# A change to a kernel

A Trainium2 kernel in raw Bass for eight cores. Each change is traced through the code before it is run; then its result is given, and at the end why.

## The inputs

From the reference program:

~~~python
kernel_name = 'mk_conv_seq_d4_conv_nchw16_3e5210'
~~~

The reference program's inputs, by name, type and shape, before any split over the cores:

~~~text
x: float32 [8, 16, 512, 512]
L0_conv_w1: float32 [16, 16, 3, 3]
L0_conv_b1: float32 [16]
L0_conv_w2: float32 [16, 16, 3, 3]
L0_conv_b2: float32 [16]
L1_conv_w1: float32 [16, 16, 3, 3]
L1_conv_b1: float32 [16]
L1_conv_w2: float32 [16, 16, 3, 3]
L1_conv_b2: float32 [16]
L2_conv_w1: float32 [16, 16, 3, 3]
L2_conv_b1: float32 [16]
L2_conv_w2: float32 [16, 16, 3, 3]
L2_conv_b2: float32 [16]
L3_conv_W1: float32 [1, 32]
L3_conv_b1: float32 [32]
L3_conv_W2: float32 [32, 16]
L3_conv_b2: float32 [16]
L3_conv_c: float32 []
L3_conv_L_multiplier: float32 []
L3_conv_init_L: float32 []
~~~

## The kernel

This version passes the check below.

~~~python
from contextlib import ExitStack
import numpy as np
import concourse.bass as bass
from concourse import mybir
ALU = mybir.AluOpType
ACT = mybir.ActivationFunctionType
F32 = mybir.dt.float32
CORES = 8
P = 128
IMAGES, CH, ROWS, COLS = 8, 16, 512, 512
Q = 32
HALF = 64
STEPS = 32
CONVS = 6
HIDDEN = 32
EPS = 1e-6
WIDTH = COLS + 2
TILES = 4
TURNED = (0, 0, 1, 1, 0, 0, 1)
NEAR = (3, 3, 3, 2, 2, 3)
FAR = (5, 3, 4, 2, 4, 3)
SUMS = 4
ORING = 2
KEPT = (None, 0, 0, 1, 1, 2)
LAG = 3.0
X_LAG = 1.3
def order():
    done, ended, jobs, now = [0] * CONVS, {}, [], 0.0
    while len(jobs) < CONVS * STEPS:
        best = None
        for c in range(CONVS):
            k, L = done[c], c + 1
            if k == STEPS or (c and done[c - 1] <= min(k + 1, STEPS - 1)):
                continue
            if L < CONVS and (k >= done[L] + NEAR[L] or k >= done[L] + FAR[L]):
                continue
            if L < CONVS and L % 2 == 0 and k >= done[L + 1] + FAR[L]:
                continue
            if c == 0 and k >= done[1] + FAR[0]:
                continue
            ready = ended[c - 1, min(k + 1, STEPS - 1)] + LAG if c else X_LAG * k
            if best is None or (max(ready, now), -c) < best[:2]:
                best = (max(ready, now), -c, c, k)
        start, _, c, k = best
        now = start + (1.33 if c == CONVS - 1 else 1.0)
        ended[c, k] = now
        done[c] += 1
        jobs.append((c, k))
    return jobs
JOBS = order()
WARMING = 4
REACH = 256 + 4 * (STEPS - 1) + 2
TABLE = REACH + COLS
SMALL = (("conv_bias", CONVS), ("w1", 1), ("b1", 1), ("out_bias", 1), ("scalars", 3))
LARGE = (("row_index", TILES * STEPS), ("w2", Q), ("distance", TABLE))
def parity(L, f):
    return (f + TURNED[L]) % 2
def seam(c, k, h, f):
    L, t = c + 1, parity(c + 1, f)
    if (h, f // 2) == (0, 0):
        first = 4 * k + 2 * t - 6 + L
        return first == -1 if L % 2 else first in (-2, 0)
    return L == CONVS and (h, f // 2, k, t) == (1, 1, STEPS - 1, 1)
def conv_kernel(nc, x, weights, small, large, out):
    with ExitStack() as ctx:
        def sb(name, shape, dt=F32):
            return ctx.enter_context(nc.sbuf_tensor(name, shape, dt))
        def sem(name):
            return ctx.enter_context(nc.semaphore(name))
        w_sb = sb("w_sb", [P, CONVS, 2, 2, 3, Q])
        small_sb = sb("small_sb", [P, sum(n for _, n in SMALL)])
        large_sb = sb("large_sb", [P, sum(n for _, n in LARGE)])
        parts = {}
        for held, names in ((small_sb, SMALL), (large_sb, LARGE)):
            at = 0
            for name, n in names:
                parts[name] = held[:, at:at + n]
                at += n
        bias_sb, w1, b1, out_bias, scalars = (parts[n] for n, _ in SMALL)
        row_sb, w2, dist_sb = (parts[n] for n, _ in LARGE)
        nears = [sb(f"near{L}", [P, NEAR[L], 2, WIDTH]) for L in range(CONVS)]
        fars = [sb(f"far{L}", [P, FAR[L], 2, WIDTH]) for L in range(CONVS)]
        kept = sb("kept", [P, 3, 2, WIDTH])
        out_tile = sb("out_tile", [P, ORING, 2, COLS])
        hidden = sb("hidden", [P, TILES, COLS])
        magnitude = sb("magnitude", [P, 4])
        final_bias = sb("final_bias", [P, 1])
        zeros = sb("zeros", [P, COLS])
        ps = ctx.enter_context(nc.psum_tensor("ps", [P, 8, COLS], F32))
        small_in, large_in = sem("small_in"), sem("large_in")
        weights_in = [sem(f"weights_in{c}") for c in range(CONVS)]
        x_near_in = [sem(f"x_near_in{i}") for i in range(NEAR[0])]
        x_far_in = [sem(f"x_far_in{i}") for i in range(FAR[0])]
        zeros_made, padded = sem("zeros_made"), sem("padded")
        prep_v, prep_a = sem("prep_v"), sem("prep_a")
        final_bias_made = sem("final_bias_made")
        hidden_made, hidden_read = sem("hidden_made"), sem("hidden_read")
        conv_done = [sem(f"conv_done{c}") for c in range(CONVS)]
        near_made = [None] + [sem(f"near_made{L}") for L in range(1, CONVS + 1)]
        far_made = [None] + [sem(f"far_made{L}") for L in range(1, CONVS)]
        next_made = [None] + [sem(f"next_made{L}") for L in range(1, CONVS)]
        kept_in = [None] + [sem(f"kept_in{L}") for L in range(1, CONVS)]
        out_stored = [sem(f"out_stored{i}") for i in range(ORING)]
        block = ctx.enter_context(nc.Block())
        def half(h):
            return slice(HALF * h, HALF * (h + 1))
        def quad(q):
            return slice(Q * q, Q * (q + 1))
        def near(L, k):
            return nears[L][:, k % NEAR[L], :, :]
        def far(L, k):
            return fars[L][:, k % FAR[L], :, :]
        def sums(j):
            at = 2 * (j % SUMS)
            return ps[:, at:at + 2, :]
        @block.sync
        def _(sp):
            def load_near(k):
                sp.dma_start(near(0, k)[:, :, 1:COLS + 1], x[k, 0]).then_inc(x_near_in[k % NEAR[0]], 16)
            def load_far(k):
                sp.dma_start(far(0, k)[:, :, 1:COLS + 1], x[k, 1]).then_inc(x_far_in[k % FAR[0]], 16)
            def keep(L):
                src, dst = near(L, 0), kept[:, KEPT[L], :, :]
                low, high = quad(TURNED[L]), quad(2 + TURNED[L])
                sp.wait_ge(near_made[L], 1)
                if L % 2 == 0:
                    for q in (low, high):
                        other = high if q == low else low
                        sp.dma_start(dst[q, 0, :], src[q, 1, :]).then_inc(kept_in[L], 16)
                        sp.dma_start(dst[q, 1, :], src[other, 0, :]).then_inc(kept_in[L], 16)
                else:
                    sp.dma_start(dst[low, :, :], src[high, :, :]).then_inc(kept_in[L], 16)
                    sp.dma_start(dst[high, 0, :], src[low, 1, :]).then_inc(kept_in[L], 16)
                    sp.dma_start(dst[high, 1, :], src[low, 0, :]).then_inc(kept_in[L], 16)
            load_near(0)
            sp.dma_start(w_sb[:, 0, :, :, :, :], weights[:, 0]).then_inc(weights_in[0], 16)
            load_far(0)
            sp.dma_start(small_sb[:, :], small).then_inc(small_in, 16)
            load_near(1)
            load_far(1)
            sp.dma_start(w_sb[:, 1, :, :, :, :], weights[:, 1]).then_inc(weights_in[1], 16)
            load_near(2)
            load_far(2)
            for c in range(2, CONVS):
                sp.dma_start(w_sb[:, c, :, :, :, :], weights[:, c]).then_inc(weights_in[c], 16)
            load_far(3)
            sp.dma_start(large_sb[:, :], large).then_inc(large_in, 16)
            load_far(4)
            sp.wait_ge(padded, 1)
            for c, k in JOBS:
                L = c + 1
                if c == 0 and k + NEAR[0] < STEPS:
                    sp.wait_ge(conv_done[0], k + 1)
                    load_near(k + NEAR[0])
                if L < CONVS and k == 0:
                    keep(L)
                if c == 1 and k + FAR[0] < STEPS:
                    sp.wait_ge(conv_done[0], k + 1)
                    sp.wait_ge(near_made[2], k + 1)
                    load_far(k + FAR[0])
                if L == CONVS:
                    sp.wait_ge(near_made[L], k + 1)
                    sp.dma_start(out[k], out_tile[:, k % ORING, :, :]).then_inc(out_stored[k % ORING], 16)
            for i in range(ORING):
                sp.wait_ge(out_stored[i], 16 * (STEPS // ORING))
        @block.tensor
        def _(pe):
            def position(k, to):
                pe.wait_ge(hidden_made, k + 1)
                for f in range(TILES):
                    for h in range(2):
                        mm = pe.matmul(to[quad(f), h, :], w2[half(h), :], hidden[half(h), f, :],
                                       start=True, stop=False)
                mm.then_inc(hidden_read, 1)
            def wait_near(c, k):
                if c == 0:
                    pe.wait_ge(x_near_in[k % NEAR[0]], 16 * (k // NEAR[0] + 1))
                else:
                    pe.wait_ge(near_made[c], k + 1)
            def wait_far(c, k):
                if c == 0:
                    pe.wait_ge(x_far_in[k % FAR[0]], 16 * (k // FAR[0] + 1))
                else:
                    pe.wait_ge(next_made[c], k + 1)
            def conv(j, c, k):
                to, L = sums(j), c + 1
                if k == 0:
                    pe.wait_ge(weights_in[c], 16)
                if j >= SUMS:
                    before, at = JOBS[j - SUMS]
                    pe.wait_ge(near_made[before + 1], at + 1)
                    if before % 2 == 0:
                        pe.wait_ge(far_made[before + 1], at + 1)
                if L == CONVS:
                    position(k, to)
                for shift in range(3):
                    for t in range(2):
                        if shift == 0 and t == 0:
                            wait_near(c, k)
                        if shift == 0 and t == 1:
                            wait_far(c, k)
                        src = far(c, k) if t else near(c, k)
                        for f in range(TILES):
                            if parity(L, f) != t:
                                continue
                            for h in range(2):
                                w = w_sb[half(h), c, t, 1 if seam(c, k, h, f) else 0, shift, :]
                                mm = pe.matmul(to[quad(f), h, :], w, src[half(h), f // 2, shift:shift + COLS],
                                               start=(shift == 0 and L < CONVS), stop=(shift == 2))
                mm.then_inc(conv_done[c], 1)
            pe.wait_ge(zeros_made, 1)
            for _ in range(WARMING):
                for f in range(TILES):
                    for h in range(2):
                        pe.matmul(ps[quad(f), 6 + h, :], zeros[half(h), 0:Q], zeros[half(h), :], start=True, stop=True)
            pe.wait_ge(padded, 1)
            for j, (c, k) in enumerate(JOBS):
                conv(j, c, k)
        @block.gpsimd
        def _(pool):
            def hand_on(L, k):
                pool.wait_ge(far_made[L], k + 1)
                if k < STEPS - 1:
                    pool.wait_ge(near_made[L], k + 2)
                    src = near(L, k + 1)
                else:
                    pool.wait_ge(kept_in[L], 48 if L % 2 else 64)
                    src = kept[:, KEPT[L], :, :]
                for q in (quad(TURNED[L]), quad(2 + TURNED[L])):
                    made = nc.gpsimd.tensor_copy(out=far(L, k)[q, :, 1:COLS + 1], in_=src[q, :, 1:COLS + 1])
                made.then_inc(next_made[L], 1)
            for L in range(CONVS):
                nc.gpsimd.memset(nears[L][:, :, :, 0:WIDTH:WIDTH - 1], 0.0)
                last = nc.gpsimd.memset(fars[L][:, :, :, 0:WIDTH:WIDTH - 1], 0.0)
            last.then_inc(padded, 1)
            pool.wait_ge(padded, 1)
            for c, k in JOBS:
                if c < CONVS - 1 and k > 0:
                    hand_on(c + 1, k - 1)
                if c < CONVS - 1 and k == STEPS - 1:
                    hand_on(c + 1, k)
        @block.scalar
        def _(act):
            def prepare():
                act.wait_ge(prep_v, 5)
                nc.scalar.activation(dist_sb, dist_sb, ACT.Ln, bias=1.0).then_inc(prep_a, 1)
                nc.scalar.activation(row_sb, row_sb, ACT.Ln, bias=1.0).then_inc(prep_a, 1)
            def hidden_rows(k):
                if k == 0:
                    act.wait_ge(prep_v, 8)
                    act.wait_ge(prep_a, 2)
                else:
                    act.wait_ge(hidden_read, k)
                for f in range(TILES):
                    row = 256 * (f // 2) + 4 * k + 2 * parity(CONVS, f)
                    width = COLS if k == 0 else min(COLS, row + P + 2)
                    at, which = REACH - row, f * STEPS + k
                    made = nc.scalar.activation(hidden[:, f, 0:width], dist_sb[:, at:at + width], ACT.Relu,
                                                bias=b1, scale=row_sb[:, which:which + 1])
                made.then_inc(hidden_made, 1)
            def relu_level(j, c, k):
                L = c + 1
                act.wait_ge(conv_done[c], k + 1)
                if k >= NEAR[L]:
                    act.wait_ge(conv_done[L], k - NEAR[L] + 1)
                if k == NEAR[L]:
                    act.wait_ge(kept_in[L], 48)
                nc.scalar.activation(near(L, k)[:, :, 1:COLS + 1], sums(j), ACT.Relu,
                                     bias=bias_sb[:, c:c + 1]).then_inc(near_made[L], 1)
                if k >= FAR[L]:
                    act.wait_ge(conv_done[L], k - FAR[L] + 1)
                nc.scalar.activation(far(L, k)[:, :, 1:COLS + 1], sums(j), ACT.Relu,
                                     bias=bias_sb[:, c:c + 1]).then_inc(far_made[L], 1)
            act.wait_ge(zeros_made, 1)
            nc.scalar.activation(magnitude[:, 3:4], zeros[:, 0:1], ACT.Ln, bias=1.0)
            act.wait_ge(small_in, 16)
            act.wait_ge(padded, 1)
            for j, (c, k) in enumerate(JOBS):
                if c % 2 == 0:
                    relu_level(j, c, k)
                if c == 2 and k == 0:
                    prepare()
                if c == 4 and k == 0:
                    hidden_rows(0)
                if c == 5 and k + 1 < STEPS:
                    hidden_rows(k + 1)
        @block.vector
        def _(dve):
            def prepare():
                dve.wait_ge(large_in, 16)
                product, abs_c, threshold = magnitude[:, 0:1], magnitude[:, 1:2], magnitude[:, 2:3]
                nc.vector.tensor_tensor(product, scalars[:, 1:2], scalars[:, 2:3], ALU.mult).then_inc(prep_v, 1)
                nc.vector.scalar_tensor_tensor(out=abs_c, in0=scalars[:, 0:1], scalar=-1.0, in1=scalars[:, 0:1],
                                               op0=ALU.mult, op1=ALU.max).then_inc(prep_v, 1)
                dve.wait_ge(prep_v, 2)
                nc.vector.scalar_tensor_tensor(out=threshold, in0=product, scalar=-1.0, in1=product,
                                               op0=ALU.mult, op1=ALU.max).then_inc(prep_v, 1)
                nc.vector.tensor_scalar(dist_sb, dist_sb, abs_c, None, ALU.mult).then_inc(prep_v, 1)
                dve.wait_ge(prep_v, 3)
                nc.vector.tensor_scalar(row_sb, row_sb, threshold, abs_c, ALU.max, ALU.mult).then_inc(prep_v, 1)
            def prepare_rows():
                dve.wait_ge(prep_a, 2)
                nc.vector.tensor_scalar(row_sb, row_sb, EPS, None, ALU.add).then_inc(prep_v, 1)
                dve.wait_ge(prep_v, 6)
                nc.vector.reciprocal(row_sb, row_sb).then_inc(prep_v, 1)
                dve.wait_ge(prep_v, 7)
                nc.vector.tensor_scalar(row_sb, row_sb, w1, None, ALU.mult).then_inc(prep_v, 1)
            def residual_level(j, c, k):
                L = c + 1
                dve.wait_ge(conv_done[c], k + 1)
                if L == 2:
                    dve.wait_ge(x_far_in[k % FAR[0]], 16 * (k // FAR[0] + 1))
                else:
                    dve.wait_ge(next_made[L - 2], k + 1)
                if L < CONVS:
                    if k >= NEAR[L]:
                        dve.wait_ge(conv_done[L], k - NEAR[L] + 1)
                    if k == NEAR[L]:
                        dve.wait_ge(kept_in[L], 64)
                    if k >= NEAR[L]:
                        dve.wait_ge(far_made[L], k - NEAR[L] + 1)
                elif k >= ORING:
                    dve.wait_ge(out_stored[k % ORING], 16 * (k // ORING))
                to = out_tile[:, k % ORING, :, :] if L == CONVS else near(L, k)[:, :, 1:COLS + 1]
                bias = final_bias[:, 0:1] if L == CONVS else bias_sb[:, c:c + 1]
                nc.vector.scalar_tensor_tensor(out=to, in0=sums(j), scalar=bias,
                                               in1=far(L - 2, k)[:, :, 1:COLS + 1], op0=ALU.add,
                                               op1=ALU.add).then_inc(near_made[L], 1)
                if L < CONVS:
                    if k >= FAR[L]:
                        dve.wait_ge(conv_done[L], k - FAR[L] + 1)
                        dve.wait_ge(near_made[L + 2], k - FAR[L] + 1)
                    dve.wait_ge(near_made[L], k + 1)
                    nc.vector.tensor_copy(out=far(L, k)[:, :, 1:COLS + 1], in_=to).then_inc(far_made[L], 1)
            nc.vector.memset(zeros[:, :], 0.0).then_inc(zeros_made, 1)
            dve.wait_ge(small_in, 16)
            nc.vector.tensor_tensor(final_bias[:, :], bias_sb[:, 5:6], out_bias, ALU.add).then_inc(final_bias_made, 1)
            dve.wait_ge(padded, 1)
            dve.wait_ge(final_bias_made, 1)
            for j, (c, k) in enumerate(JOBS):
                if c % 2:
                    residual_level(j, c, k)
                if c == 2 and k == 0:
                    prepare()
                if c == 3 and k == 0:
                    prepare_rows()
def tiles_of(w, c):
    w = np.transpose(w, (2, 3, 1, 0))
    L = c + 1
    pairs = np.zeros((2, 2, CH, 2, 2, 3, 2, CH), w.dtype)
    for shift in range(3):
        for pair, row_in, row_out, dy in ((0, 0, 0, 0), (0, 1, 0, 1), (0, 1, 1, 0),
                                          (1, 0, 0, 2), (1, 0, 1, 1), (1, 1, 1, 2)):
            pairs[pair, row_in, :, :, :, shift, row_out, :] = w[dy, shift][:, None, None, :]
    if L % 2:
        pairs[0, 1, :, :, 1, :, 1, :] = 0
        pairs[1, 0, :, :, 1, :, 0, :] = 0
    else:
        begins = (3 - L // 2) % 2
        pairs[0, 0, :, begins, 1, :, 0, :] = 0
        pairs[1, 1, :, 1 - begins, 1, :, 1, :] = 0
    quads = np.empty_like(pairs)
    for t in range(2):
        for pair in range(2):
            quads[(t + pair + TURNED[c]) % 2, :, :, t] = pairs[pair, :, :, t]
    return np.tile(quads.reshape(HALF, 2, 2, 3, Q), (2, 1, 1, 1, 1))
def kernel(**inputs):
    import concourse.bacc as bacc
    from concourse.bass_utils import run_bass_kernel_spmd
    a = {k: np.asarray(v) for k, v in inputs.items()}
    f32 = np.float32
    def tiled(v):
        def pairs(first):
            return np.roll(v, -first, 1).reshape(CH, 2, 2, STEPS, 2, 2, COLS).transpose(3, 1, 4, 5, 0, 2, 6)
        near = pairs(-6)
        far = np.array(near)
        far[:, :, 0] = pairs(-2)[:, :, 0]
        return np.stack([near.reshape(STEPS, P, 2, COLS), far.reshape(STEPS, P, 2, COLS)], 1)
    convs = [(a[f"L{n}_conv_w{i}"], a[f"L{n}_conv_b{i}"]) for n in range(3) for i in (1, 2)]
    w2 = np.zeros((2, 2, HIDDEN, 2, CH), f32)
    for e in range(2):
        w2[:, e, :, e, :] = a["L3_conv_W2"]
    group = P * np.arange(2)[:, None] + np.arange(2)
    distance = np.maximum(REACH + group.reshape(4, 1) - np.arange(TABLE), 0)
    f, k = np.arange(TILES)[:, None], np.arange(STEPS)
    rows = (256 * (f // 2) + 4 * k + 2 * parity(CONVS, f)).reshape(1, -1) + group.reshape(4, 1)
    constants = {
        "conv_bias": np.stack([np.tile(b, 8) for _, b in convs], 1),
        "w1": np.tile(a["L3_conv_W1"].reshape(HIDDEN), 4),
        "b1": np.tile(a["L3_conv_b1"], 4),
        "out_bias": np.tile(a["L3_conv_b2"], 8),
        "scalars": np.tile(np.stack([a["L3_conv_c"], a["L3_conv_L_multiplier"], a["L3_conv_init_L"]]), P),
        "row_index": np.repeat(rows.astype(f32), Q, 0),
        "w2": w2,
        "distance": np.repeat(distance.astype(f32), Q, 0),
    }
    shared = {
        "weights": np.stack([tiles_of(w, c) for c, (w, _) in enumerate(convs)], 1),
        "small": np.concatenate([constants[n].reshape(P, -1) for n, _ in SMALL], 1),
        "large": np.concatenate([constants[n].reshape(P, -1) for n, _ in LARGE], 1),
    }
    shared = {name: np.ascontiguousarray(v) for name, v in shared.items()}
    in_maps = [{"x": tiled(a["x"][n]), **shared} for n in range(CORES)]
    nc = bacc.Bacc("TRN2", target_bir_lowering=False, num_devices=1)
    aps = {name: nc.dram_tensor(name, v.shape, mybir.dt.from_np(v.dtype), kind="ExternalInput").ap()
           for name, v in in_maps[0].items()}
    out = nc.dram_tensor("out", (STEPS, P, 2, COLS), F32, kind="ExternalOutput").ap()
    conv_kernel(nc, out=out, **aps)
    results = run_bass_kernel_spmd(nc, in_maps, core_ids=list(range(CORES))).results
    images = [np.asarray(r["out"]).reshape(STEPS, 2, 2, 2, CH, 2, COLS)[:, :, ::-1 if TURNED[CONVS] else 1]
              .transpose(4, 1, 5, 0, 2, 3, 6).reshape(CH, ROWS, COLS) for r in results]
    return np.stack(images)
~~~

## The check

Each version is built for the chip and then run in the instruction-level simulator with its race detector on. The run must end, and the outputs must be finite and agree with the reference within bounds. A version can fail by a data race, a semaphore race, a deadlock, NaN or inf, wrong values, a read of memory that it has not written, or a refusal by the build. The simulator fills memory that was never written with NaN and refuses most reads of bytes that still belong to an earlier tile.

## Change 1, to the kernel above

~~~diff
--- before.py
+++ after.py
@@ -15,13 +15,15 @@
 HIDDEN = 32
 EPS = 1e-6
 WIDTH = COLS + 2
+PLANE = COLS // 2
 TILES = 4
+SHARED = (0,)
 TURNED = (0, 0, 1, 1, 0, 0, 1)
 NEAR = (3, 3, 3, 2, 2, 3)
-FAR = (5, 3, 4, 2, 4, 3)
-SUMS = 4
-ORING = 2
-KEPT = (None, 0, 0, 1, 1, 2)
+FAR = (5, 3, 4, 2, 5, 3)
+SUMS = 3
+PAIR_SUMS = 2
+ODD, EVEN = (PLANE + 1, 1, PLANE + 2), (0, PLANE + 1, 1)
 LAG = 3.0
 X_LAG = 1.3
 def order():
@@ -42,12 +44,13 @@
             if best is None or (max(ready, now), -c) < best[:2]:
                 best = (max(ready, now), -c, c, k)
         start, _, c, k = best
-        now = start + (1.33 if c == CONVS - 1 else 1.0)
+        now = start + (0.83 if c in SHARED else 1.0) + (0.33 if c == CONVS - 1 else 0.0)
         ended[c, k] = now
         done[c] += 1
         jobs.append((c, k))
     return jobs
 JOBS = order()
+SHARED_TURNS = {job: n for n, job in enumerate(job for job in JOBS if job[0] in SHARED)}
 WARMING = 4
 REACH = 256 + 4 * (STEPS - 1) + 2
 TABLE = REACH + COLS
@@ -67,7 +70,7 @@
             return ctx.enter_context(nc.sbuf_tensor(name, shape, dt))
         def sem(name):
             return ctx.enter_context(nc.semaphore(name))
-        w_sb = sb("w_sb", [P, CONVS, 2, 2, 3, Q])
+        w_sb = [sb(f"w{c}", [P, 5 if c in SHARED else 3, 2, 2, Q]) for c in range(CONVS)]
         small_sb = sb("small_sb", [P, sum(n for _, n in SMALL)])
         large_sb = sb("large_sb", [P, sum(n for _, n in LARGE)])
         parts = {}
@@ -80,12 +83,13 @@
         row_sb, w2, dist_sb = (parts[n] for n, _ in LARGE)
         nears = [sb(f"near{L}", [P, NEAR[L], 2, WIDTH]) for L in range(CONVS)]
         fars = [sb(f"far{L}", [P, FAR[L], 2, WIDTH]) for L in range(CONVS)]
-        kept = sb("kept", [P, 3, 2, WIDTH])
-        out_tile = sb("out_tile", [P, ORING, 2, COLS])
+        near_sums = {L: sb(f"near_sums{L}", [P, PAIR_SUMS, 2, PLANE]) for L in SHARED}
+        far_sums = {L: sb(f"far_sums{L}", [P, PAIR_SUMS, 2, PLANE]) for L in SHARED}
+        shared_sb = sb("shared_sb", [P, 2, 2, PLANE])
         hidden = sb("hidden", [P, TILES, COLS])
         magnitude = sb("magnitude", [P, 4])
         final_bias = sb("final_bias", [P, 1])
-        zeros = sb("zeros", [P, COLS])
+        kept = [None] + [nc.dram_tensor(f"kept{L}", (2, Q, 2, WIDTH), F32, kind="Internal").ap() for L in range(1, CONVS)]
         ps = ctx.enter_context(nc.psum_tensor("ps", [P, 8, COLS], F32))
         small_in, large_in = sem("small_in"), sem("large_in")
         weights_in = [sem(f"weights_in{c}") for c in range(CONVS)]
@@ -99,8 +103,14 @@
         near_made = [None] + [sem(f"near_made{L}") for L in range(1, CONVS + 1)]
         far_made = [None] + [sem(f"far_made{L}") for L in range(1, CONVS)]
         next_made = [None] + [sem(f"next_made{L}") for L in range(1, CONVS)]
+        last_in = [None] + [sem(f"last_in{L}") for L in range(1, CONVS)]
+        weights_made = {c: sem(f"weights_made{c}") for c in SHARED}
+        near_sums_made = {c: sem(f"near_sums_made{c}") for c in SHARED}
+        far_sums_made = {c: sem(f"far_sums_made{c}") for c in SHARED}
+        shared_done, shared_read = sem("shared_done"), sem("shared_read")
+        added = {c: sem(f"added{c}") for c in SHARED}
         kept_in = [None] + [sem(f"kept_in{L}") for L in range(1, CONVS)]
-        out_stored = [sem(f"out_stored{i}") for i in range(ORING)]
+        out_stored = [sem(f"out_stored{i}") for i in range(FAR[4])]
         block = ctx.enter_context(nc.Block())
         def half(h):
             return slice(HALF * h, HALF * (h + 1))
@@ -113,6 +123,8 @@
         def sums(j):
             at = 2 * (j % SUMS)
             return ps[:, at:at + 2, :]
+        def shared(n):
+            return ps[:, 2 * SUMS + n % 2, :].rearrange("p (h n) -> p h n", h=2)
         @block.sync
         def _(sp):
             def load_near(k):
@@ -120,29 +132,33 @@
             def load_far(k):
                 sp.dma_start(far(0, k)[:, :, 1:COLS + 1], x[k, 1]).then_inc(x_far_in[k % FAR[0]], 16)
             def keep(L):
-                src, dst = near(L, 0), kept[:, KEPT[L], :, :]
+                src, dst = near(L, 0), kept[L]
                 low, high = quad(TURNED[L]), quad(2 + TURNED[L])
                 sp.wait_ge(near_made[L], 1)
                 if L % 2 == 0:
-                    for q in (low, high):
-                        other = high if q == low else low
-                        sp.dma_start(dst[q, 0, :], src[q, 1, :]).then_inc(kept_in[L], 16)
-                        sp.dma_start(dst[q, 1, :], src[other, 0, :]).then_inc(kept_in[L], 16)
-                else:
-                    sp.dma_start(dst[low, :, :], src[high, :, :]).then_inc(kept_in[L], 16)
-                    sp.dma_start(dst[high, 0, :], src[low, 1, :]).then_inc(kept_in[L], 16)
-                    sp.dma_start(dst[high, 1, :], src[low, 0, :]).then_inc(kept_in[L], 16)
+                    for i, (q, other) in enumerate(((low, high), (high, low))):
+                        sp.dma_start(dst[i, :, 0, :], src[q, 1, :]).then_inc(kept_in[L], 16)
+                        sp.dma_start(dst[i, :, 1, :], src[other, 0, :]).then_inc(kept_in[L], 16)
+                else:
+                    sp.dma_start(dst[0], src[high, :, :]).then_inc(kept_in[L], 16)
+                    sp.dma_start(dst[1, :, 0, :], src[low, 1, :]).then_inc(kept_in[L], 16)
+                    sp.dma_start(dst[1, :, 1, :], src[low, 0, :]).then_inc(kept_in[L], 16)
+            def complete_last(L):
+                sp.wait_ge(kept_in[L], 48 if L % 2 else 64)
+                sp.wait_ge(far_made[L], STEPS)
+                for i, q in enumerate((quad(TURNED[L]), quad(2 + TURNED[L]))):
+                    sp.dma_start(far(L, STEPS - 1)[q, :, :], kept[L][i]).then_inc(last_in[L], 16)
             load_near(0)
-            sp.dma_start(w_sb[:, 0, :, :, :, :], weights[:, 0]).then_inc(weights_in[0], 16)
+            sp.dma_start(w_sb[0][:, 0:3, :, :, :], weights[:, 0]).then_inc(weights_in[0], 16)
             load_far(0)
             sp.dma_start(small_sb[:, :], small).then_inc(small_in, 16)
             load_near(1)
             load_far(1)
-            sp.dma_start(w_sb[:, 1, :, :, :, :], weights[:, 1]).then_inc(weights_in[1], 16)
+            sp.dma_start(w_sb[1][:, 0:3, :, :, :], weights[:, 1]).then_inc(weights_in[1], 16)
             load_near(2)
             load_far(2)
             for c in range(2, CONVS):
-                sp.dma_start(w_sb[:, c, :, :, :, :], weights[:, c]).then_inc(weights_in[c], 16)
+                sp.dma_start(w_sb[c][:, 0:3, :, :, :], weights[:, c]).then_inc(weights_in[c], 16)
             load_far(3)
             sp.dma_start(large_sb[:, :], large).then_inc(large_in, 16)
             load_far(4)
@@ -151,18 +167,24 @@
                 L = c + 1
                 if c == 0 and k + NEAR[0] < STEPS:
                     sp.wait_ge(conv_done[0], k + 1)
+                    if 0 in SHARED:
+                        sp.wait_ge(near_sums_made[0], k + 1)
                     load_near(k + NEAR[0])
                 if L < CONVS and k == 0:
                     keep(L)
+                if L < CONVS and k == STEPS - 1:
+                    complete_last(L)
                 if c == 1 and k + FAR[0] < STEPS:
                     sp.wait_ge(conv_done[0], k + 1)
                     sp.wait_ge(near_made[2], k + 1)
+                    if 0 in SHARED:
+                        sp.wait_ge(far_sums_made[0], k + 1)
                     load_far(k + FAR[0])
                 if L == CONVS:
                     sp.wait_ge(near_made[L], k + 1)
-                    sp.dma_start(out[k], out_tile[:, k % ORING, :, :]).then_inc(out_stored[k % ORING], 16)
-            for i in range(ORING):
-                sp.wait_ge(out_stored[i], 16 * (STEPS // ORING))
+                    sp.dma_start(out[k], far(4, k)[:, :, 1:COLS + 1]).then_inc(out_stored[k % FAR[4]], 16)
+            for i in range(FAR[4]):
+                sp.wait_ge(out_stored[i], 16 * ((STEPS - 1 - i) // FAR[4] + 1))
         @block.tensor
         def _(pe):
             def position(k, to):
@@ -180,39 +202,71 @@
             def wait_far(c, k):
                 if c == 0:
                     pe.wait_ge(x_far_in[k % FAR[0]], 16 * (k // FAR[0] + 1))
+                elif k == STEPS - 1:
+                    pe.wait_ge(last_in[c], 32)
                 else:
                     pe.wait_ge(next_made[c], k + 1)
+            def wait_banks(j, c, k):
+                if j >= SUMS:
+                    before, at = JOBS[j - SUMS]
+                    if before in SHARED:
+                        pe.wait_ge(added[before], at + 1)
+                    else:
+                        pe.wait_ge(near_made[before + 1], at + 1)
+                        if before % 2 == 0:
+                            pe.wait_ge(far_made[before + 1], at + 1)
+                if c in SHARED and SHARED_TURNS[c, k] >= 2:
+                    pe.wait_ge(shared_read, SHARED_TURNS[c, k] - 1)
+            def columns(c, k):
+                if c not in SHARED:
+                    steps = [(i, ODD[i], 0) for i in range(3)] + [(i, EVEN[i], PLANE) for i in range(3)]
+                    return steps, steps
+                odd, even = [(4, ODD[0], 0), (2, ODD[2], 0)], [(0, EVEN[0], PLANE), (3, EVEN[2], PLANE)]
+                return [None] + odd + even, odd + [None] + even
             def conv(j, c, k):
                 to, L = sums(j), c + 1
                 if k == 0:
                     pe.wait_ge(weights_in[c], 16)
-                if j >= SUMS:
-                    before, at = JOBS[j - SUMS]
-                    pe.wait_ge(near_made[before + 1], at + 1)
-                    if before % 2 == 0:
-                        pe.wait_ge(far_made[before + 1], at + 1)
+                    if c in SHARED:
+                        pe.wait_ge(weights_made[c], 1)
+                wait_banks(j, c, k)
                 if L == CONVS:
                     position(k, to)
-                for shift in range(3):
+                steps = columns(c, k)
+                count, started = len(steps[0]), {(h, f, at): L == CONVS for h in range(2) for f in range(TILES)
+                                                 for at in (0, PLANE)}
+                for n in range(count):
                     for t in range(2):
-                        if shift == 0 and t == 0:
-                            wait_near(c, k)
-                        if shift == 0 and t == 1:
-                            wait_far(c, k)
+                        if n == 0:
+                            (wait_far if t else wait_near)(c, k)
+                        if n == 0 and c in SHARED:
+                            pe.wait_ge(far_sums_made[c] if t else near_sums_made[c], k + 1)
                         src = far(c, k) if t else near(c, k)
                         for f in range(TILES):
                             if parity(L, f) != t:
                                 continue
                             for h in range(2):
-                                w = w_sb[half(h), c, t, 1 if seam(c, k, h, f) else 0, shift, :]
-                                mm = pe.matmul(to[quad(f), h, :], w, src[half(h), f // 2, shift:shift + COLS],
-                                               start=(shift == 0 and L < CONVS), stop=(shift == 2))
+                                end = 1 if seam(c, k, h, f) else 0
+                                if steps[h][n] is None:
+                                    both = (far_sums if t else near_sums)[c][half(h), k % PAIR_SUMS, f // 2, :]
+                                    mm = pe.matmul(shared(SHARED_TURNS[c, k])[quad(f), h, :],
+                                                   w_sb[c][half(h), 1, t, end, :], both, start=True, stop=True)
+                                    last_shared = mm
+                                    continue
+                                i, first, at = steps[h][n]
+                                last = n == count - 1 if L == CONVS else at not in [s[2] for s in steps[h][n + 1:] if s]
+                                mm = pe.matmul(to[quad(f), h, at:at + PLANE], w_sb[c][half(h), i, t, end, :],
+                                               src[half(h), f // 2, first:first + PLANE],
+                                               start=not started[h, f, at], stop=last)
+                                started[h, f, at] = True
+                    if n == 2 and c in SHARED:
+                        last_shared.then_inc(shared_done, 1)
                 mm.then_inc(conv_done[c], 1)
             pe.wait_ge(zeros_made, 1)
             for _ in range(WARMING):
                 for f in range(TILES):
                     for h in range(2):
-                        pe.matmul(ps[quad(f), 6 + h, :], zeros[half(h), 0:Q], zeros[half(h), :], start=True, stop=True)
+                        pe.matmul(ps[quad(f), 6 + h, :], hidden[half(h), 0, 0:Q], hidden[half(h), 0, :], start=True, stop=True)
             pe.wait_ge(padded, 1)
             for j, (c, k) in enumerate(JOBS):
                 conv(j, c, k)
@@ -220,12 +274,8 @@
         def _(pool):
             def hand_on(L, k):
                 pool.wait_ge(far_made[L], k + 1)
-                if k < STEPS - 1:
-                    pool.wait_ge(near_made[L], k + 2)
-                    src = near(L, k + 1)
-                else:
-                    pool.wait_ge(kept_in[L], 48 if L % 2 else 64)
-                    src = kept[:, KEPT[L], :, :]
+                pool.wait_ge(near_made[L], k + 2)
+                src = near(L, k + 1)
                 for q in (quad(TURNED[L]), quad(2 + TURNED[L])):
                     made = nc.gpsimd.tensor_copy(out=far(L, k)[q, :, 1:COLS + 1], in_=src[q, :, 1:COLS + 1])
                 made.then_inc(next_made[L], 1)
@@ -237,8 +287,6 @@
             for c, k in JOBS:
                 if c < CONVS - 1 and k > 0:
                     hand_on(c + 1, k - 1)
-                if c < CONVS - 1 and k == STEPS - 1:
-                    hand_on(c + 1, k)
         @block.scalar
         def _(act):
             def prepare():
@@ -251,28 +299,46 @@
                     act.wait_ge(prep_a, 2)
                 else:
                     act.wait_ge(hidden_read, k)
+                dist, rows = dist_sb.rearrange("p (o n) -> p o n", o=2), hidden.rearrange("p f (o n) -> p f o n", o=2)
                 for f in range(TILES):
                     row = 256 * (f // 2) + 4 * k + 2 * parity(CONVS, f)
-                    width = COLS if k == 0 else min(COLS, row + P + 2)
-                    at, which = REACH - row, f * STEPS + k
-                    made = nc.scalar.activation(hidden[:, f, 0:width], dist_sb[:, at:at + width], ACT.Relu,
+                    width = PLANE if k == 0 else min(PLANE, (row + P + 2) // 2)
+                    at, which = (REACH - row) // 2, f * STEPS + k
+                    made = nc.scalar.activation(rows[:, f, :, 0:width], dist[:, :, at:at + width], ACT.Relu,
                                                 bias=b1, scale=row_sb[:, which:which + 1])
                 made.then_inc(hidden_made, 1)
+            def read_shared(c, k):
+                n = SHARED_TURNS[c, k]
+                act.wait_ge(shared_done, n + 1)
+                if n >= 2:
+                    before, at = list(SHARED_TURNS)[n - 2]
+                    act.wait_ge(added[before], at + 1)
+                nc.scalar.activation(shared_sb[:, n % 2, :, :], shared(n), ACT.Identity,
+                                     bias=bias_sb[:, c:c + 1]).then_inc(shared_read, 1)
             def relu_level(j, c, k):
                 L = c + 1
-                act.wait_ge(conv_done[c], k + 1)
-                if k >= NEAR[L]:
-                    act.wait_ge(conv_done[L], k - NEAR[L] + 1)
-                if k == NEAR[L]:
-                    act.wait_ge(kept_in[L], 48)
-                nc.scalar.activation(near(L, k)[:, :, 1:COLS + 1], sums(j), ACT.Relu,
-                                     bias=bias_sb[:, c:c + 1]).then_inc(near_made[L], 1)
+                to = near(L, k)[:, :, 1:COLS + 1]
+                if c in SHARED:
+                    read_shared(c, k)
+                    act.wait_ge(added[c], k + 1)
+                    nc.scalar.activation(to, to, ACT.Relu).then_inc(near_made[L], 1)
+                    act.wait_ge(near_made[L], k + 1)
+                else:
+                    act.wait_ge(conv_done[c], k + 1)
+                    if k >= NEAR[L]:
+                        act.wait_ge(conv_done[L], k - NEAR[L] + 1)
+                    if k == NEAR[L]:
+                        act.wait_ge(kept_in[L], 48)
+                    nc.scalar.activation(to, sums(j), ACT.Relu, bias=bias_sb[:, c:c + 1]).then_inc(near_made[L], 1)
                 if k >= FAR[L]:
                     act.wait_ge(conv_done[L], k - FAR[L] + 1)
-                nc.scalar.activation(far(L, k)[:, :, 1:COLS + 1], sums(j), ACT.Relu,
-                                     bias=bias_sb[:, c:c + 1]).then_inc(far_made[L], 1)
+                if c in SHARED:
+                    nc.scalar.activation(far(L, k)[:, :, 1:COLS + 1], to, ACT.Copy).then_inc(far_made[L], 1)
+                else:
+                    nc.scalar.activation(far(L, k)[:, :, 1:COLS + 1], sums(j), ACT.Relu,
+                                         bias=bias_sb[:, c:c + 1]).then_inc(far_made[L], 1)
             act.wait_ge(zeros_made, 1)
-            nc.scalar.activation(magnitude[:, 3:4], zeros[:, 0:1], ACT.Ln, bias=1.0)
+            nc.scalar.activation(magnitude[:, 3:4], hidden[:, 0, 0:1], ACT.Ln, bias=1.0)
             act.wait_ge(small_in, 16)
             act.wait_ge(padded, 1)
             for j, (c, k) in enumerate(JOBS):
@@ -305,41 +371,78 @@
                 nc.vector.reciprocal(row_sb, row_sb).then_inc(prep_v, 1)
                 dve.wait_ge(prep_v, 7)
                 nc.vector.tensor_scalar(row_sb, row_sb, w1, None, ALU.mult).then_inc(prep_v, 1)
+            def weight_sums(c):
+                dve.wait_ge(weights_in[c], 16)
+                a_b_c = w_sb[c].rearrange("p i t e n -> p i (t e n)")
+                nc.vector.tensor_tensor(a_b_c[:, 3, :], a_b_c[:, 2, :], a_b_c[:, 1, :], ALU.subtract)
+                nc.vector.tensor_tensor(a_b_c[:, 4, :], a_b_c[:, 0, :], a_b_c[:, 1, :],
+                                        ALU.subtract).then_inc(weights_made[c], 1)
+            def pair_sums(src, to):
+                return nc.vector.tensor_tensor(to, src[:, :, PLANE + 1:COLS + 1], src[:, :, 1:PLANE + 1], ALU.add)
+            def input_sums(k):
+                if k >= PAIR_SUMS:
+                    dve.wait_ge(conv_done[0], k - PAIR_SUMS + 1)
+                dve.wait_ge(x_near_in[k % NEAR[0]], 16 * (k // NEAR[0] + 1))
+                pair_sums(near(0, k), near_sums[0][:, k % PAIR_SUMS, :, :]).then_inc(near_sums_made[0], 1)
+                dve.wait_ge(x_far_in[k % FAR[0]], 16 * (k // FAR[0] + 1))
+                pair_sums(far(0, k), far_sums[0][:, k % PAIR_SUMS, :, :]).then_inc(far_sums_made[0], 1)
+            def add_shared(j, c, k):
+                L = c + 1
+                dve.wait_ge(conv_done[c], k + 1)
+                if k >= NEAR[L]:
+                    dve.wait_ge(conv_done[L], k - NEAR[L] + 1)
+                if k == NEAR[L]:
+                    dve.wait_ge(kept_in[L], 48)
+                dve.wait_ge(shared_read, SHARED_TURNS[c, k] + 1)
+                to, both = near(L, k)[:, :, 1:COLS + 1], shared_sb[:, SHARED_TURNS[c, k] % 2, :, :]
+                nc.vector.tensor_tensor(to.rearrange("p s (o n) -> p s o n", o=2),
+                                        sums(j).rearrange("p s (o n) -> p s o n", o=2),
+                                        both.unsqueeze(2).broadcast_to((P, 2, 2, PLANE)), ALU.add).then_inc(added[c], 1)
             def residual_level(j, c, k):
                 L = c + 1
                 dve.wait_ge(conv_done[c], k + 1)
                 if L == 2:
                     dve.wait_ge(x_far_in[k % FAR[0]], 16 * (k // FAR[0] + 1))
+                elif k == STEPS - 1:
+                    dve.wait_ge(last_in[L - 2], 32)
                 else:
                     dve.wait_ge(next_made[L - 2], k + 1)
                 if L < CONVS:
                     if k >= NEAR[L]:
                         dve.wait_ge(conv_done[L], k - NEAR[L] + 1)
+                        dve.wait_ge(far_made[L], k - NEAR[L] + 1)
                     if k == NEAR[L]:
                         dve.wait_ge(kept_in[L], 64)
-                    if k >= NEAR[L]:
-                        dve.wait_ge(far_made[L], k - NEAR[L] + 1)
-                elif k >= ORING:
-                    dve.wait_ge(out_stored[k % ORING], 16 * (k // ORING))
-                to = out_tile[:, k % ORING, :, :] if L == CONVS else near(L, k)[:, :, 1:COLS + 1]
+                else:
+                    dve.wait_ge(conv_done[4], k + 1)
+                old = far(L - 2, k)[:, :, 1:COLS + 1]
+                to = old if L == CONVS else near(L, k)[:, :, 1:COLS + 1]
                 bias = final_bias[:, 0:1] if L == CONVS else bias_sb[:, c:c + 1]
-                nc.vector.scalar_tensor_tensor(out=to, in0=sums(j), scalar=bias,
-                                               in1=far(L - 2, k)[:, :, 1:COLS + 1], op0=ALU.add,
+                nc.vector.scalar_tensor_tensor(out=to, in0=sums(j), scalar=bias, in1=old, op0=ALU.add,
                                                op1=ALU.add).then_inc(near_made[L], 1)
                 if L < CONVS:
                     if k >= FAR[L]:
                         dve.wait_ge(conv_done[L], k - FAR[L] + 1)
                         dve.wait_ge(near_made[L + 2], k - FAR[L] + 1)
+                        if L == 4:
+                            dve.wait_ge(out_stored[k % FAR[4]], 16 * (k // FAR[4]))
                     dve.wait_ge(near_made[L], k + 1)
                     nc.vector.tensor_copy(out=far(L, k)[:, :, 1:COLS + 1], in_=to).then_inc(far_made[L], 1)
-            nc.vector.memset(zeros[:, :], 0.0).then_inc(zeros_made, 1)
+            nc.vector.memset(hidden[:, 0, :], 0.0).then_inc(zeros_made, 1)
+            for c in SHARED:
+                weight_sums(c)
+            input_sums(0)
             dve.wait_ge(small_in, 16)
             nc.vector.tensor_tensor(final_bias[:, :], bias_sb[:, 5:6], out_bias, ALU.add).then_inc(final_bias_made, 1)
             dve.wait_ge(padded, 1)
             dve.wait_ge(final_bias_made, 1)
             for j, (c, k) in enumerate(JOBS):
+                if c == 0 and k + 1 < STEPS:
+                    input_sums(k + 1)
                 if c % 2:
                     residual_level(j, c, k)
+                elif c in SHARED:
+                    add_shared(j, c, k)
                 if c == 2 and k == 0:
                     prepare()
                 if c == 3 and k == 0:
@@ -363,13 +466,15 @@
     for t in range(2):
         for pair in range(2):
             quads[(t + pair + TURNED[c]) % 2, :, :, t] = pairs[pair, :, :, t]
-    return np.tile(quads.reshape(HALF, 2, 2, 3, Q), (2, 1, 1, 1, 1))
+    return np.tile(quads.reshape(HALF, 2, 2, 3, Q).transpose(0, 3, 1, 2, 4), (2, 1, 1, 1, 1))
 def kernel(**inputs):
     import concourse.bacc as bacc
     from concourse.bass_utils import run_bass_kernel_spmd
     a = {k: np.asarray(v) for k, v in inputs.items()}
     f32 = np.float32
+    columns = np.concatenate([np.arange(1, COLS, 2), np.arange(0, COLS, 2)])
     def tiled(v):
+        v = v[:, :, columns]
         def pairs(first):
             return np.roll(v, -first, 1).reshape(CH, 2, 2, STEPS, 2, 2, COLS).transpose(3, 1, 4, 5, 0, 2, 6)
         near = pairs(-6)
@@ -381,7 +486,8 @@
     for e in range(2):
         w2[:, e, :, e, :] = a["L3_conv_W2"]
     group = P * np.arange(2)[:, None] + np.arange(2)
-    distance = np.maximum(REACH + group.reshape(4, 1) - np.arange(TABLE), 0)
+    places = np.concatenate([np.arange(1, TABLE, 2), np.arange(0, TABLE, 2)])
+    distance = np.maximum(REACH + group.reshape(4, 1) - places, 0)
     f, k = np.arange(TILES)[:, None], np.arange(STEPS)
     rows = (256 * (f // 2) + 4 * k + 2 * parity(CONVS, f)).reshape(1, -1) + group.reshape(4, 1)
     constants = {
@@ -408,5 +514,5 @@
     conv_kernel(nc, out=out, **aps)
     results = run_bass_kernel_spmd(nc, in_maps, core_ids=list(range(CORES))).results
     images = [np.asarray(r["out"]).reshape(STEPS, 2, 2, 2, CH, 2, COLS)[:, :, ::-1 if TURNED[CONVS] else 1]
-              .transpose(4, 1, 5, 0, 2, 3, 6).reshape(CH, ROWS, COLS) for r in results]
+              .transpose(4, 1, 5, 0, 2, 3, 6).reshape(CH, ROWS, COLS)[:, :, np.argsort(columns)] for r in results]
     return np.stack(images)
~~~

### Trace

1. The diff, in order.
- Constants: `PLANE` is 256, `SHARED` is (0,), `FAR[4]` goes 4 to 5, `SUMS` goes 4 to 3, and the column tables `ODD`/`EVEN` are added; `order()` timing changes.
- Buffers: per-conv `w_sb[c]`; `near_sums`, `far_sums` and `shared_sb` are new; `kept` moves to DRAM; `out_tile` and `zeros` are removed.
- Semaphores: `last_in`, `weights_made`, `near_sums_made`, `far_sums_made`, `shared_done`, `shared_read`, `added`, and five `out_stored`.
- SP: `keep` to DRAM, `complete_last`, extra waits before loads, and stores from `far(4, k)`.
- PE: 256-column matmuls, `shared(n)` in banks 6 and 7, `wait_banks`; the warming matmuls read `hidden`.
- Pool: `hand_on` loses its last case.
- ACT: `read_shared`, in-place Relu, two-plane hidden rows.
- DVE: `weight_sums`, `input_sums`, `add_shared`, and an in-place final level.
- Host: column permutation, weight transpose, distance permutation, inverse permutation.

2. SBUF space per partition: weights 10240, nears 16×4112 = 65792, fars 22×4112 = 90464, sums and shared 12288, hidden 8192, large 4216, small pieces about 70. That is about 191 KB in decimal, against about 208 KiB usable. It fits by a wide margin. PSUM: sums in banks 0 to 5, shared in 6 and 7.

3. Column geometry. Odd columns sit at 1..256, even ones at 257..512, pads at 0 and 513. Odd output 2m+1 needs even m (257+m), odd m (1+m), even m+1 (258+m): `ODD` = (257, 1, 258). At m=255 the last is 513, the zero pad. Even output 2m needs odd m-1 (m), 257+m, 1+m: `EVEN` = (0, 257, 1). At m=0 it reads pad 0. Both are right.

4. The shared form. Shared is b(O+E). The odd output then needs (a-b)E[m] + cE[m+1]: index 4 is `0 - 1` at `ODD[0]`, index 2 at `ODD[2]`. The even output needs aO[m-1] + (c-b)O[m]: index 0 at `EVEN[0]`, index 3 is `2 - 1` at `EVEN[2]`. This matches `columns`. Both `end` variants are differenced, so the seams hold. The host transpose gives (shift, t, end, Q), matching `w_sb[c][:, 0:3]`.

5. Does a second `start=True` in one bank destroy a sum? By the Trainium skill's PSUM page, `first_mm` clears bits over the bank and quadrant, not data. For convs 1 to 4, plane 0 runs at n=0..2 and finishes before plane 256 starts at n=3. For conv 0, h=0 has odd at n=1,2 and even at 3,4; h=1 has odd at 0,1 and even at 3,4. No partial sum is open when the other plane starts. Shared matmuls are single groups. Conv 5 is started by `position` across 512 columns, then all are `start=False`; plane 0 gets no stop flag, but `last_mm` behaves as 0x0 on the same page. The sums are right.

6. Shared bank handover. `last_shared` at n=2 is the final h=1 matmul, also the last instruction emitted in that round. The h=0 ones are earlier, and matmuls complete in program order. Turn n≥2 waits `shared_read >= n-1`, so the bank's former reader is done. The sums banks wait `added` for conv 0, whose only PSUM sums reader is DVE. Warming writes to banks 6 and 7 come earlier on the same engine. No collision.

7. `shared_sb` slot: ACT for n=2 waits `added[0] >= 1`; DVE reads after `shared_read >= n+1`. Can `add_shared` for k=3 overwrite near(1,0) while ACT copies it to far(1,0)? DVE waits `conv_done[1] >= 1`; conv(1,0) waited `next_made[1] >= 1`, and that copy waited `far_made[1] >= 1`. `kept_in[1] >= 48` covers the DMA reads. In place, ACT waits `added` before Relu and its own `near_made` before Copy. Closed.

8. Input sums. `input_sums(k+1)` runs on DVE at job (0,k), before `add_shared`. Is the far load there? load_far(k+1) is issued by SP at job (1,k-4) and needs `near_made[2] >= k-3`, from DVE itself. `order` permits (0,k) only if k < done[1]+3, so (1,k-3) is already before it. At k=4, load_far(5) needs (1,0), and done[1] is at least 2. load_near(k+1) comes from (0,k-2). The slot reuse waits `conv_done[0] >= k-1` for row k. SP's waits on `near_sums_made` and `far_sums_made` protect the source slots. No cycle closes.

9. The other waits point to earlier or equal jobs. PE job j waits on j-3; hidden rows for k come at (5,k-1). `order` constraints only bound one count by another, and a larger FAR loosens them, so the list still completes.

10. Final step k=31. `complete_last(L)` waits all kept increments (48 or 64) and `far_made[L] >= 32`, then makes two DMAs; readers wait `last_in >= 32`. Entry i=0 is the low quad in both `keep` and `complete_last`. The full width is copied, pads included; SP waited `padded` first, and the kept pads came from the near pads. Earlier readers of the slot are ordered through the far writer's waits. Pool ends at `hand_on(L, 30)`, which reads near 31: `near_made >= 32`.

11. Output in far(4,k). DVE waits `conv_done[5]`'s sum, `next_made[4]` or `last_in[4]`, and `conv_done[4] >= k+1`, so conv 4 has stopped reading. SP stores after `near_made[6] >= k+1`. The new far(4,k) at k=5 waits `out_stored[0] >= 16`; at k=31, `out_stored[1] >= 96`, six stores k=1..26. (5,26) precedes (3,31) since k < done[5]+5. Final waits: 7,7,6,6,6 stores per slot, 32 in all.

12. `hidden` as the zero source: DVE memsets slot 0, and PE and ACT wait `zeros_made`. ACT overwrites it at (4,0) after `conv_done[4]`, later than the warming in PE order. k=0 writes both planes fully. Offset (382-row)/2 is 0..191, plus 256 is 447 = TABLE/2. Odd x maps to place at0+2m+1, giving row+group-x. Width (row+130)/2 covers every nonzero distance.

13. Operands: `add_shared` has one PSUM tensor, an SBUF operand repeated by step 0, and three free dimensions, and all start at partition 0. `weight_sums` writes indices 3 and 4 from 0..2 with no dependence between the two. `rearrange` on a handle and `unsqueeze`/`broadcast_to` on an AP rest on unprinted builder code. The host inverse `np.argsort(columns)` undoes the permutation.

14. Weighing: no fault stands. The riskiest new access is the near(1,k) write by DVE, closed by `dve.wait_ge(conv_done[L], k - NEAR[L] + 1)` through the hand-on chain; next is the output held in far(4,k), closed by the `out_stored` wait. Residual doubt lies in the builder's AP methods and the missing stop flag on plane 0 of conv 5. The forecast is a pass.

Verdict before the run: it passes the check (chance of passing: 84 in 100).

### Result

The version failed with a data race.

~~~text
PsumBankConflict: PSUM bank conflict (core 0): PE WRITE(ps) and the earlier PE WRITE(ps) both use PSUM bank 6, partitions 0-31, and nothing orders them: the earlier instruction is PE instruction #33 and engine PE is only synchronized with PE instructions through #0. PSUM collision: two Tensor Engine matmuls from different row tiles (stationary operands at SBUF partitions 0 and 64, tiling mode 64x32) write the same PSUM bank quadrant (partitions 0-31 and 0-31) without ordering. The PE array runs different row tiles of one tiling mode concurrently; on trn2 this is NRT error 1004 (PSUM_COLLISION) at 4 or more fp32 columns per matmul and silently wrong sums at 1-2 columns.
Prior Instruction I-415 :  PE Matmult wait:S[near_sums_made0]>=1 out=[dt.float32@ps_set+3072:[[4096, 32], [1, 256]]] in=[dt.float32@near_sums0_set:[[1024, 64], [1, 256]], dt.float32@w0_set+128:[[640, 64], [1, 32]]] start_tensor_calc=True stop_tensor_calc=True tile_size=(64, 32) tile_position=(0, 0) 
Current Instruction I-434 :  PE Matmult out=[dt.float32@ps_set+3328:[[4096, 32], [1, 256]]] in=[dt.float32@near_sums0_set+65536:[[1024, 64], [1, 256]], dt.float32@w0_set+41088:[[640, 64], [1, 32]]] start_tensor_calc=True stop_tensor_calc=True tile_size=(64, 32) tile_position=(64, 0) 
~~~

## Trying a fix

The message names two PE writes of bank 6, partitions 0-31: I-415 at `ps` offset 3072 = 6*512 with operands from SBUF partition 0, and I-434 at 3328 with operands from partition 64. They are the h = 0 and h = 1 matmuls of one shared sum. The changed `shared(n)` gives both halves bank 6 + n % 2, split by columns only, while `half(h)` picks the row tile, and different row tiles are not ordered. `sums(j)` and the warming matmuls give each h its own bank. A repair must do so for `shared` too: banks 6 and 7 by h. Successive turns then share both banks, so PE's write of turn n must wait for ACT's read of turn n-1, or those two collide. This keeps `SUMS` at 3. No other printed matmul mixes h within a bank.

~~~diff
--- before.py
+++ after.py
@@ -125,5 +125,5 @@
             return ps[:, at:at + 2, :]
         def shared(n):
-            return ps[:, 2 * SUMS + n % 2, :].rearrange("p (h n) -> p h n", h=2)
+            return ps[:, 2 * SUMS:2 * SUMS + 2, 0:PLANE]
         @block.sync
         def _(sp):
@@ -216,6 +216,6 @@
                         if before % 2 == 0:
                             pe.wait_ge(far_made[before + 1], at + 1)
-                if c in SHARED and SHARED_TURNS[c, k] >= 2:
-                    pe.wait_ge(shared_read, SHARED_TURNS[c, k] - 1)
+                if c in SHARED and SHARED_TURNS[c, k] >= 1:
+                    pe.wait_ge(shared_read, SHARED_TURNS[c, k])
             def columns(c, k):
                 if c not in SHARED:
~~~

Row tile 0 now writes only bank 6 and row tile 64 only bank 7, in warming and in shared sums. `shared_read >= n` covers turns 0 to n-1, so ACT has left both banks. The wait could only deadlock through ACT's previous (0, k-1) job, which depends on earlier PE jobs. The shape stays 128 by 2 by 256. Conv 5's missing stop on plane 0 and other unreached accesses remain the main doubt. A pass is likely. Chance of passing: 86 in 100.

The patched version passed the check.

The pass confirms the cure: each `h` now has its own bank, and conv 5's missing stop raised no report. The try says that a repair must give each `h` its own bank; that is too strict, since the rule also allows one bank if a wait on completion stands between the two row tiles' writes. It was not run on a chip. Given up is the overlap of PE's next conv 0 job with ACT's read of the previous shared sum. The wait stands at the head of `conv`, so it also delays sums matmuls that do not touch banks 6 and 7. No run tested the wait alone. The argument `n` of `shared` is now unused.

## Why change 1 failed

The PSUM page of the Trainium skill gives the rule: different row tiles may not write one bank × quadrant at once, and software must keep them apart. Before the change every PSUM output was written as `to[quad(f), h, :]` or, in warming, at `6 + h`, where the second index chooses the bank, so each row tile kept its own.

Harm on a chip is unclear (not run). The skill reports error 1004 for colliding writes of this width, yet says matmuls start and end in program order.

The trace in hindsight. Step 6 went wrong. It notes that the h=0 writes are earlier, adds "matmuls complete in program order", and closes with "No collision". It examined only handover between turns and from warming, never the two row tiles inside one turn, and took queue order as enough.

Step 2's "shared in banks 6 and 7" never asked which index chooses the bank: it is `n % 2`, while `h` chooses only a half of it. Step 5 tested `start=True` against the written-bits and said nothing of row tiles. Step 14's "no fault stands" rests on these gaps, and its residual doubts do not include the shared banks; its doubt about the missing stop flag drew no report from the patched version. Evaluating `shared(0)[quad(0), h, :]` for both `h`, beside `half(h)`, would have shown the fault. The space sum, column geometry and output-slot counts recount correctly.

To carry over. When a change repacks PSUM outputs of matmuls whose operands start at different row tiles, compute the bank and quadrant for each row tile. A written-bits argument or TensorE queue order does not clear two row tiles of one tiling mode that write one bank × quadrant; they need different banks or quadrants, or a wait on completion or an explicit drain between the writes.
